# A change to a kernel

A Trainium2 kernel in Tile for eight cores. Each change is traced through the code before it is run; then its result is given, and at the end why.

## The inputs

From the reference program:

~~~python
kernel_name = 'mk_macaron_d1_jaxref_r4_042ac3'
~~~

The reference program's inputs, by name, type and shape, before any split over the cores:

~~~text
L0_attn_x: bfloat16 [8, 1024, 256]
L0_attn_Wq: bfloat16 [256, 256]
L0_attn_bq: bfloat16 [256]
L0_attn_Wk: bfloat16 [256, 64]
L0_attn_bk: bfloat16 [64]
L0_attn_Wv: bfloat16 [256, 64]
L0_attn_bv: bfloat16 [64]
L0_attn_Wc: bfloat16 [64, 64]
L0_attn_We: bfloat16 [64, 64]
L0_attn_Wo: bfloat16 [256, 256]
L0_attn_bo: bfloat16 [256]
L0_attn_gamma: bfloat16 [256]
L0_attn_beta: bfloat16 [256]
L0_ffn_W_r: bfloat16 [256, 256]
L0_ffn_W_k: bfloat16 [256, 256]
L0_ffn_W_v: bfloat16 [256, 256]
L0_ffn_mu_r: bfloat16 [256]
L0_ffn_mu_k: bfloat16 [256]
~~~

## The kernel

This version passes the check below.

~~~python
import numpy as np
import ml_dtypes
from contextlib import ExitStack
from concourse import bass, mybir
AF = mybir.ActivationFunctionType
OP = mybir.AluOpType
BF = mybir.dt.bfloat16
F32 = mybir.dt.float32
STEPS = [(0, 1), (1, 2), (3, 2), (5, 2), (7, 1)]
NS = len(STEPS)
VPEN = 0.1
STEPBIAS = 4.0
LN_EPS = 1e-5
EPS = 1e-6
NEG = -1e30
def input_shard_spec():
    return {"L0_attn_x": (("core_a", "core_b", "hbm"), None, None)}
def _consts():
    k = np.arange(128)
    ident = np.eye(128, dtype=np.float32)
    mneg = np.where(np.arange(64)[None, :] >= (k % 64)[:, None], 0.0, NEG)
    blk = np.tile((k[:, None] // 16 == np.arange(8)[None, :]).astype(np.float32), (1, 4))
    par = ((k[:, None] // 16) % 2 == np.arange(2)[None, :]).astype(np.float32)
    return np.concatenate([ident, mneg, blk, par], axis=1).astype(ml_dtypes.bfloat16)
class Bank:
    def __init__(self, shape, dt):
        self.shape, self.dt, self.t, self.left, self.users, self.slot = shape, dt, None, 0, 0, None
class Op:
    def __init__(self, alts, deps, banks, bias):
        self.alts, self.deps, self.banks, self.bias = alts, deps, banks, bias
        self.succ, self.prio, self.end, self.eng = [], 0.0, None, None
class Graph:
    LAT = 0.2
    def __init__(self):
        self.ops, self.writers, self.readers = [], {}, {}
        self.avail = {}
        self.bias = 0.0
    def add(self, alts, r=(), w=()):
        deps, banks, t0 = set(), [], 0.0
        for k in r:
            deps.update(self.writers.get(k, ()))
            t0 = max(t0, self.avail.get(k, 0.0))
        for k in w:
            deps.update(self.writers.get(k, ()))
            deps.update(self.readers.get(k, ()))
        op = Op(alts, deps, [], self.bias)
        op.t0 = t0
        deps.discard(op)
        for k in list(r) + list(w):
            b = k[0] if isinstance(k, tuple) else k
            if isinstance(b, Bank) and b not in op.banks:
                op.banks.append(b)
                b.left += 1
                b.users += 1
        for k in r:
            self.readers.setdefault(k, []).append(op)
        for k in w:
            self.writers.setdefault(k, []).append(op)
        for d in deps:
            d.succ.append(op)
        self.ops.append(op)
        return op
    def schedule(self, alloc, keep_busy):
        for op in reversed(self.ops):
            op.prio = min(a[1] for a in op.alts) + max([s.prio + self.LAT for s in op.succ], default=0.0)
        for op in self.ops:
            op.rank = op.prio + op.bias
        free = {}
        slots = [0.0] * 8
        busy = [None] * 8
        npend = {op: len(op.deps) for op in self.ops}
        ready = [op for op in self.ops if not op.deps]
        while ready:
            best = None
            cands = []
            for op in ready:
                opens = [b for b in op.banks if b.slot is None]
                ts = 0.0
                if opens:
                    fr = sorted(slots[i] for i in range(8) if busy[i] is None)
                    if len(fr) < len(opens):
                        continue
                    ts = fr[len(opens) - 1] + self.LAT
                choice = None
                for i, (e, c, fn) in enumerate(op.alts):
                    t = max(free.get(e, 0.0), op.t0, ts)
                    for d in op.deps:
                        t = max(t, d.end + (0.0 if d.eng == e == "T" else 0.13 if d.eng == e else self.LAT))
                    sc = t + c + (VPEN if e == "V" else 0.0)
                    if choice is None or sc < choice[0] - 1e-9:
                        choice = (sc, t, i, e, c, fn)
                cands.append((choice[1], op, choice))
            assert cands, "PSUM deadlock"
            lo = min(c[0] for c in cands)
            near = [c for c in cands if c[0] <= lo + 0.12]
            _, op, (_, t, i, e, c, fn) = max(near, key=lambda x: x[1].rank)
            end = t + c
            ready.remove(op)
            for b in op.banks:
                if b.slot is None:
                    b.slot = min((j for j in range(8) if busy[j] is None), key=lambda j: slots[j])
                    busy[b.slot] = b
                    b.t = alloc(b)
            if e == "T" and t - free.get("T", 0.0) > 0.25:
                for b in op.banks:
                    if b.left == b.users and b.dt == F32 and b.shape[0] == 128:
                        keep_busy(b, t - free.get("T", 0.0) - 0.1)
                        break
            fn()
            op.end, op.eng = end, e
            free[e] = end
            for b in op.banks:
                b.left -= 1
                slots[b.slot] = max(slots[b.slot], end)
                if b.left == 0:
                    busy[b.slot] = None
            for s in op.succ:
                npend[s] -= 1
                if npend[s] == 0:
                    ready.append(s)
        assert all(op.end is not None for op in self.ops)
        print("predicted", max(op.end for op in self.ops), free)
def cV(cols, k=1, ptr=0):
    return (cols / 0.96 / k + 65 + 60 * ptr) / 1e3
def cA(cols, psum=True, ap=0):
    return (cols / 1.2 + (50 if psum else 93) + 93 * ap) / 1e3
def cG(cols, cyc=2):
    return (cols * cyc / 1.4 + 185) / 1e3
def cT(cols, n=1):
    return n * max(cols * 0.5, 27) / 1e3
def kernel(tc, ins, outs):
    nc = tc.nc
    V, A, G, T = nc.vector, nc.scalar, nc.gpsimd, nc.tensor
    I = {k.replace("L0_attn_", "").replace("L0_", ""): v for k, v in ins.items()}
    out = outs[0]
    cst = nc.inline_tensor(_consts(), name="consts")
    with ExitStack() as es:
        W = es.enter_context(tc.sbuf_pool(name="w", bufs=1))
        PS = es.enter_context(tc.psum_pool(name="ps", bufs=1))
        gr = Graph()
        cnt = [0]
        def sb(shape, dt=BF):
            cnt[0] += 1
            return W.tile(shape, dt, name=f"t{cnt[0]}")
        def ps(shape, dt=F32):
            return Bank(shape, dt)
        def alloc(b):
            return PS.tile(b.shape, b.dt, tag=f"b{b.slot}", bufs=1, name=f"b{b.slot}")
        def keep_busy(b, gap):
            d = " ".join("abcde"[:len(b.shape) - 1])
            o = b.t[:].rearrange(f"p {d} -> p ({d})")
            n = min(256, int(np.prod(b.shape[1:])))
            for _ in range(int(gap * 1e3 / (n * 0.45))):
                T.matmul(o[:, 0:n], ident, ones[:, 0:n], start=True, stop=True, skip_group_check=True)
        neg1 = W.tile([128, 1], F32, name="neg1")
        V.memset(neg1[:], -1.0)
        xall = W.tile([128, 8, 256], BF, name="xall")
        cs = W.tile([128, 128 + 64 + 32 + 2], BF, name="cs")
        n0 = STEPS[0][1]
        nc.sync.dma_start(out=xall[:, 0:n0], in_=I["x"][0, 0:128 * n0, :].rearrange("(c p) d -> p c d", p=128))
        A.dma_start(out=cs[:], in_=cst[:, :])
        rows = W.tile([8, 128], BF, name="rows")
        V.memset(rows[:], 0.0)
        nc.sync.dma_start(out=rows[0:2, :], in_=I["ffn_mu_r"].rearrange("(j r) -> j r", j=2))
        nc.sync.dma_start(out=rows[2:4, :], in_=I["ffn_mu_k"].rearrange("(j r) -> j r", j=2))
        wn = {}
        for n, e in (("ffn_W_k", A), ("ffn_W_r", A), ("ffn_W_v", nc.sync)):
            t = W.tile([128, 2, 256], BF, name=n)
            e.dma_start(out=t[:], in_=I[n].rearrange("(o p) c -> p o c", p=128))
            wn[n] = t
        nc.sync.dma_start(out=xall[:, n0:8], in_=I["x"][0, 128 * n0:1024, :].rearrange("(c p) d -> p c d", p=128))
        wkv_n = W.tile([128, 2, 2, 64], BF, name="wkv_n")
        nc.sync.dma_start(out=wkv_n[:, 0], in_=I["Wk"].rearrange("(o p) c -> p o c", p=128))
        nc.sync.dma_start(out=wkv_n[:, 1], in_=I["Wv"].rearrange("(o p) c -> p o c", p=128))
        wc = W.tile([64, 64], BF, name="wc")
        we = W.tile([64, 64], BF, name="we")
        nc.sync.dma_start(out=wc[:], in_=I["Wc"][:, :])
        nc.sync.dma_start(out=we[:], in_=I["We"][:, :])
        wq_n = W.tile([128, 2, 256], BF, name="wq_n")
        nc.sync.dma_start(out=wq_n[:], in_=I["Wq"].rearrange("(o p) c -> p o c", p=128))
        wo = W.tile([128, 2, 256], BF, name="wo")
        nc.sync.dma_start(out=wo[:], in_=I["Wo"].rearrange("(o p) c -> p o c", p=128))
        G.dma_start(out=rows[4:5, 0:64], in_=I["bk"].rearrange("(o r) -> o r", o=1))
        G.dma_start(out=rows[5:6, 0:64], in_=I["bv"].rearrange("(o r) -> o r", o=1))
        rz = W.tile([128, 2, 256], BF, name="rz")
        V.memset(rz[:], 0.0)
        V.memset(rz[32:33, 0], 1.0)
        for j in range(2):
            G.dma_start(out=rz[0:1, 0, j * 128:(j + 1) * 128].rearrange("o (g r) -> o g r", g=4),
                        in_=I["bq"].rearrange("(o g j r) -> o j g r", o=1, g=4, j=2)[:, j])
        nc.sync.dma_start(out=rz[0:1, 1, :], in_=I["bo"].rearrange("(o r) -> o r", o=1))
        bc = {}
        for n in ("gamma", "beta"):
            t = W.tile([128, 256], BF, name=n)
            nc.sync.dma_start(out=t[:], in_=I[n].rearrange("(o c) -> o c", o=1).to_broadcast([128, 256]))
            bc[n] = t
        ident = cs[:, 0:128]
        mneg = cs[:, 128:192]
        blk = cs[:, 192:224]
        ones = W.tile([128, 256], BF, name="ones")
        V.memset(ones[:], 1.0)
        par = W.tile([128, 2], F32, name="par")
        warm = W.tile([128, 1], F32, name="warm")
        A.activation(warm[:], neg1[:], AF.Exp)
        xT1 = W.tile([128, 2, 1025], BF, name="xT1")
        xT3 = W.tile([128, 2, 1025], BF, name="xT3")
        V.memset(xT1[:, :, 0:1], 0.0)
        V.memset(xT3[:, :, 0:1], 0.0)
        v1 = W.tile([128, 8, 4, 17], BF, name="v1")
        G.memset(v1[:], 1.0)
        nhalf = W.tile([128, 2], F32, name="nhalf")
        G.memset(nhalf[:], -0.5)
        kft = W.tile([128, 8, 128], BF, name="kft")
        every = [W.tile([128, 8, 256 * STEPS[i][1]], BF, name=f"every{i}") for i in range(NS)]
        gr.avail.update({"x0": 3.5, "cs": 3.6, "mu": 4.5, "ffn_W_k": 4.4, "ffn_W_r": 5.1, "ffn_W_v": 5.8,
                         **{f"x{i}": 6.7 for i in range(1, NS)}, "wkv": 8.0, "wc": 8.7, "we": 9.5, "wq": 10.0, "wo": 11.0,
                         "rows": 5.0, "rz0": 6.0, "rz1": 12.0, "gamma": 12.5, "beta": 13.0})
        vec = W.tile([128, 8], F32, name="vec")
        vecb = W.tile([128, 8], BF, name="vecb")
        omu = W.tile([128, 4], F32, name="omu")
        gr.add([("V", 0.1, lambda: V.tensor_copy(par[:], cs[:, 224:226]))], ["cs"], ["par"])
        b0 = ps([128, 8], BF)
        gr.add([("T", 0.1, lambda: T.transpose(b0.t[:], rows[:], ident[0:8, 0:8]))], ["mu", "cs", "rows"], [b0])
        gr.add([("V", 0.1, lambda: V.tensor_copy(vec[:], b0.t[:]))], [b0], ["vec"])
        gr.add([("V", 0.1, lambda: V.tensor_copy(vecb[:], b0.t[:]))], [b0], ["vecb"])
        gr.add([("V", 0.1, lambda: V.tensor_scalar(omu[:], vec[:, 0:4], -1.0, 1.0, OP.mult, OP.add))], ["vec"], ["omu"])
        mix = {}
        def prep_w(n, off):
            b = ps([128, 2, 256], BF)
            def tr():
                for ct in range(2):
                    for dt in range(2):
                        T.transpose(b.t[:, ct, dt * 128:(dt + 1) * 128], wn[n][:, dt, ct * 128:(ct + 1) * 128], ident)
            gr.add([("T", cT(512), tr)], [n, "cs"], [b])
            if off is None:
                wt = sb([128, 2, 256])
                gr.add([("V", cV(512), lambda: V.tensor_scalar_mul(wt[:], b.t[:], 0.25)),
                        ("A", cA(512), lambda: A.mul(wt[:], b.t[:], 0.25))], [b], [n + "T"])
                mix[n] = wt
                return
            wa, wb = sb([128, 2, 256]), sb([128, 2, 256])
            for ct in range(2):
                for wt, sc, kk in ((wa, vec, off), (wb, omu, off)):
                    gr.add([("V", cV(256, 1, 1), lambda wt=wt, sc=sc, ct=ct: V.tensor_scalar_mul(
                                wt[:, ct], b.t[:, ct], sc[:, off + ct:off + ct + 1])),
                            ("A", cA(256, True, 1), lambda wt=wt, sc=sc, ct=ct: A.activation(
                                wt[:, ct], b.t[:, ct], AF.Copy, scale=sc[:, off + ct:off + ct + 1]))],
                           [b, "vec" if wt is wa else "omu"], [n + "T"])
            mix[n] = (wa, wb)
        prep_w("ffn_W_k", 2)
        prep_w("ffn_W_r", 0)
        prep_w("ffn_W_v", None)
        b1 = ps([64, 5, 128], BF)
        def tr_attn():
            T.transpose(b1.t[:, 0, 0:64], wc[:], ident[0:64, 0:64])
            for kv in range(2):
                for o in range(2):
                    T.transpose(b1.t[:, 1 + 2 * kv + o, :], wkv_n[:, kv, o, :], ident)
        tsb = sb([64, 5, 128])
        gr.add([("T", cT(128, 5), tr_attn)], ["wc", "wkv", "cs"], [b1])
        def cp_attn():
            A.copy(tsb[:, 0, 0:64], b1.t[:, 0, 0:64])
            A.copy(tsb[:, 1:5, :], b1.t[:, 1:5, :])
        gr.add([("A", cA(512) + cA(64), cp_attn)], [b1], ["tsb"])
        b2 = ps([64, 64])
        mrep, mm1 = sb([64, 4, 2, 16]), sb([64, 64])
        gr.add([("T", cT(64), lambda: T.matmul(b2.t[:], tsb[:, 0, 0:64], we[:], start=True, stop=True))],
               ["tsb", "we"], [b2])
        gr.add([("V", cV(128), lambda: V.tensor_copy(
            mrep[:], b2.t[:].rearrange("i (g f) -> i g f", g=4).unsqueeze(2).to_broadcast([64, 4, 2, 16])))], [b2], ["mrep"])
        gr.add([("V", cV(64), lambda: V.tensor_copy(mm1[:], b2.t[:]))], [b2], ["mm1"])
        wkk, wvv = sb([128, 2, 128]), sb([128, 2, 64])
        b3 = ps([128, 2, 192])
        mrf = mrep[:].rearrange("i a b c -> i (a b c)")
        def mm_kv():
            for o in range(2):
                T.matmul(b3.t[:, o, 0:128], tsb[:, 1 + o, :], mrf, start=True, stop=True)
                T.matmul(b3.t[:, o, 128:192], tsb[:, 3 + o, :], mm1[:], start=True, stop=True)
        gr.add([("T", cT(384), mm_kv)], ["tsb", "mrep", "mm1"], [b3])
        gr.add([("V", cV(256), lambda: V.tensor_copy(wkk[:], b3.t[:, :, 0:128]))], [b3], ["wkk"])
        gr.add([("V", cV(128), lambda: V.tensor_copy(wvv[:], b3.t[:, :, 128:192]))], [b3], ["wvv"])
        bvc = sb([64, 128])
        gr.add([("V", cV(128), lambda: V.tensor_copy(bvc[:], vecb[0:64, 5:6].to_broadcast([64, 128])))], ["vecb"], ["bvc"])
        b4 = ps([128, 65])
        def mm_b():
            T.matmul(b4.t[:, 0:64], bvc[:], mm1[:], start=True, stop=True)
            T.matmul(b4.t[:, 64:65], mrf, vecb[0:64, 4:5], start=True, stop=True)
        gr.add([("T", cT(66), mm_b)], ["bvc", "mm1", "mrep", "vecb"], [b4])
        bvv, bk0, bk1 = sb([128, 64], F32), sb([128, 1], F32), sb([128, 1], F32)
        def cp_b():
            V.tensor_copy(bvv[:], b4.t[:, 0:64])
            V.tensor_copy(bk0[:], b4.t[:, 64:65])
            V.tensor_scalar_add(bk1[:], b4.t[:, 64:65], 1.0)
        gr.add([("V", 0.3, cp_b)], [b4], ["bkv"])
        wq = sb([128, 2, 2, 128])
        for j in range(2):
            wqo = wq[:, :, j].rearrange("p o (g r) -> p o g r", g=4)
            wqi = wq_n[:].rearrange("p o (g j r) -> p o j g r", g=4, j=2)[:, :, j]
            gr.add([("G", cG(256, 1), lambda wqo=wqo, wqi=wqi: G.tensor_copy(wqo, wqi)),
                    ("V", cV(256, 2), lambda wqo=wqo, wqi=wqi: V.tensor_copy(wqo, wqi)),
                    ("A", cA(256, False), lambda wqo=wqo, wqi=wqi: A.copy(wqo, wqi))], ["wq"], ["wqp"])
        def stats(src, key, NC, psum=None):
            st, mv, rs = sb([128, NC, 6], F32), sb([128, NC, 2], F32), sb([128, NC], F32)
            for c in range(NC):
                gr.add([("V", cV(256), lambda c=c: V.bn_stats(st[:, c], src()[:, c]))], [(psum, c)] if psum else [key], [(st.name, c)])
            for c in range(NC):
                gr.add([("V", 0.075, lambda c=c: V.bn_aggr(mv[:, c], st[:, c]))], [(st.name, c)], [(mv.name, c)])
            ve = sb([128, NC], F32)
            def g():
                G.tensor_scalar_add(ve[:], mv[:, :, 1], LN_EPS)
                G.tensor_tensor(rs[:], ve[:], nhalf[:, 0:NC], OP.pow)
            gr.add([("G", 0.62 + 0.16 * NC, g)], [(mv.name, c) for c in range(NC)], [rs.name])
            return mv, rs
        def ln(src, key, NC):
            mv, rs = stats(src, key, NC)
            xn = sb([128, NC, 256])
            for c in range(NC):
                gr.add([("V", cV(256, 4, 2), lambda c=c: V.tensor_scalar(
                    xn[:, c], src()[:, c], mv[:, c, 0:1], rs[:, c:c + 1], OP.subtract, OP.mult))],
                    [key, rs.name, (mv.name, c)], [(xn.name, c)])
            return xn
        def to_chan(xn, dst, dkey, NC):
            b = ps([128, 2, 128 * NC], BF)
            def tr(c):
                for o in range(2):
                    T.transpose(b.t[:, o, c * 128:(c + 1) * 128], xn[:, c, o * 128:(o + 1) * 128], ident)
            for c in range(NC):
                gr.add([("T", cT(256), lambda c=c: tr(c))], [(xn.name, c), "cs"], [(b, c)])
            gr.add([("A", cA(256 * NC), lambda: A.copy(dst, b.t[:])),
                    ("V", cV(256 * NC), lambda: V.tensor_copy(dst, b.t[:]))], [(b, c) for c in range(NC)], [dkey])
        def ffn(x, xkey, xT, xTk, s, dst, dkey):
            tile0, NC = STEPS[s]
            t0, N = tile0 * 128, NC * 128
            xn = ln(x, xkey, NC)
            to_chan(xn, xT[:, :, t0 + 1:t0 + N + 1], (xTk, s), NC)
            xk = [(xTk, s)] + ([(xTk, s - 1)] if s else [])
            kb, rb, vb = ps([128, 2, N]), ps([128, NC, 256]), ps([128, NC, 256])
            kr, k2, th, u = sb([128, 2, N]), sb([128, 2, N]), sb([128, NC, 256]), sb([128, NC, 256])
            def mk():
                wa, wb = mix["ffn_W_k"]
                for dt in range(2):
                    n = 0
                    for o in range(2):
                        for w, sh in ((wa, 1), (wb, 0)):
                            T.matmul(kb.t[:, dt], w[:, o, dt * 128:(dt + 1) * 128], xT[:, o, t0 + sh:t0 + sh + N],
                                     start=n == 0, stop=n == 3)
                            n += 1
            gr.add([("T", cT(1024 * NC), mk)], xk + ["ffn_W_kT"], [kb])
            gr.add([("A", cA(256 * NC), lambda: A.activation(kr[:], kb.t[:], AF.Relu)),
                    ("V", cV(256 * NC), lambda: V.tensor_scalar_max(kr[:], kb.t[:], 0.0))], [kb], [kr.name])
            gr.add([("V", cV(256 * NC, 2), lambda: V.tensor_tensor(k2[:], kr[:], kr[:], OP.mult)),
                    ("A", cA(256 * NC, False), lambda: A.activation(k2[:], kr[:], AF.Square)),
                    ("G", cG(256 * NC), lambda: G.tensor_tensor(k2[:], kr[:], kr[:], OP.mult))], [kr.name], [k2.name])
            def mr():
                wa, wb = mix["ffn_W_r"]
                for c in range(NC):
                    n = 0
                    for o in range(2):
                        for w, sh in ((wa, 1), (wb, 0)):
                            T.matmul(rb.t[:, c], xT[:, o, t0 + c * 128 + sh:t0 + c * 128 + sh + 128], w[:, o],
                                     start=n == 0, stop=n == 3)
                            n += 1
            gr.add([("T", cT(1024 * NC), mr)], xk + ["ffn_W_rT"], [rb])
            gr.add([("A", cA(256 * NC), lambda: A.activation(th[:], rb.t[:], AF.Tanh, scale=0.5))], [rb], [th.name])
            def mvv():
                for c in range(NC):
                    for dt in range(2):
                        T.matmul(vb.t[:, c], k2[:, dt, c * 128:(c + 1) * 128], mix["ffn_W_v"][:, dt],
                                 start=dt == 0, stop=dt == 1)
            gr.add([("T", cT(512 * NC), mvv)], [k2.name, "ffn_W_vT"], [vb])
            gr.add([("V", cV(256 * NC), lambda: V.scalar_tensor_tensor(u[:], th[:], 1.0, vb.t[:], OP.add, OP.mult))],
                   [th.name, vb], [u.name])
            gr.add([("V", cV(256 * NC, 2), lambda: V.tensor_tensor(dst, u[:], x(), OP.add)),
                    ("G", cG(256 * NC), lambda: G.tensor_tensor(dst, u[:], x(), OP.add))], [u.name, xkey], [dkey])
        def attn(x1, s):
            tile0, NC = STEPS[s]
            t0, N = tile0 * 128, NC * 128
            xk = ("x1", s)
            x1b = sb([128, NC, 256])
            bb = bc["beta"][:].unsqueeze(1).to_broadcast([128, NC, 256])
            gr.add([("G", cG(256 * NC), lambda: G.tensor_tensor(x1b[:], x1[:], bb, OP.add)),
                    ("V", cV(256 * NC, 2), lambda: V.tensor_tensor(x1b[:], x1[:], bb, OP.add))], [xk, "beta"], [x1b.name])
            xn = ln(lambda: x1[:], xk, NC)
            xT = sb([128, 2, N])
            to_chan(xn, xT[:], xT.name, NC)
            kb = ps([128, N])
            def mk():
                for o in range(2):
                    T.matmul(kb.t[:], wkk[:, o], xT[:, o], start=o == 0, stop=o == 1)
            gr.add([("T", cT(2 * N), mk)], [xT.name, "wkk"], [kb])
            ke, kf, kfm = sb([128, N]), sb([128, N]), sb([128, 2, N])
            gr.add([("A", cA(N, True, 1), lambda: A.activation(ke[:], kb.t[:], AF.Exp, bias=bk0[:]))], [kb, "bkv"], [ke.name])
            gr.add([("V", cV(N, 4), lambda: V.tensor_scalar_min(ke[:], ke[:], 1.0))], [ke.name], [ke.name + "m"])
            gr.add([("V", cV(N, 1, 1), lambda: V.scalar_tensor_tensor(kf[:], kb.t[:], bk1[:], ke[:], OP.add, OP.max))],
                   [kb, ke.name + "m", "bkv"], [kf.name])
            for p in range(2):
                gr.add([("V", cV(N, 4, 1), lambda p=p: V.tensor_scalar_mul(kfm[:, p], kf[:], par[:, p:p + 1])),
                        ("A", cA(N, False, 1), lambda p=p: A.activation(kfm[:, p], kf[:], AF.Copy, scale=par[:, p:p + 1]))],
                       [kf.name, "par"], [kfm.name])
            tbk = ps([128, NC, 128], BF)
            def trk():
                for c in range(NC):
                    T.transpose(tbk.t[:, c], kf[:, c * 128:(c + 1) * 128], ident)
            gr.add([("T", cT(N), trk)], [kf.name], [tbk])
            gr.add([("A", cA(N), lambda: A.copy(kft[:, tile0:tile0 + NC, :], tbk.t[:])),
                    ("V", cV(N), lambda: V.tensor_copy(kft[:, tile0:tile0 + NC, :], tbk.t[:]))], [tbk], [("kft", s)])
            vb = ps([128, NC, 64])
            def mv_():
                for c in range(NC):
                    for o in range(2):
                        T.matmul(vb.t[:, c], xT[:, o, c * 128:(c + 1) * 128], wvv[:, o], start=o == 0, stop=o == 1)
            gr.add([("T", cT(N), mv_)], [xT.name, "wvv"], [vb])
            gr.add([("V", cV(64 * NC), lambda: V.tensor_tensor(
                v1[:, tile0:tile0 + NC, :, 0:16], vb.t[:].rearrange("p c (g d) -> p c g d", g=4),
                bvv[:].rearrange("p (g d) -> p g d", g=4).unsqueeze(1).to_broadcast([128, NC, 4, 16]), OP.add))],
                [vb, "bkv"], [("v1", s)])
            qb = ps([128, 2, N])
            def mq():
                for j in range(2):
                    for o in range(2):
                        T.matmul(qb.t[:, j], wq[:, o, j], xT[:, o],
                                 start=o == 0, stop=False)
                    T.matmul(qb.t[:, j], rz[:, 0, j * 128:(j + 1) * 128], ones[:, 0:N], start=False, stop=True)
            gr.add([("T", cT(6 * N), mq)], [xT.name, "wqp", "rz0"], [qb])
            qe, qf = sb([128, 2, N]), sb([128, 2, N])
            gr.add([("A", cA(256 * NC, True, 1), lambda: A.activation(qe[:], qb.t[:], AF.Exp, bias=neg1[:]))], [qb], [qe.name])
            gr.add([("V", cV(256 * NC), lambda: V.scalar_tensor_tensor(qf[:], qe[:], 1.0, qb.t[:], OP.min, OP.max))],
                   [qb, qe.name], [qf.name])
            sT = sb([128, 4, NC, 2, 2, 64])
            for gp in range(2):
                gs = (2 * gp, 2 * gp + 1)
                sp = {g: ps([128, NC, 2, 2, 64]) for g in gs}
                def sc(gs=gs, sp=sp):
                    for g in gs:
                        T.matmul(sp[g].t[:].rearrange("k c p j q -> k (c p j) q"), ident,
                                 mneg.unsqueeze(1).to_broadcast([128, 4 * NC, 64]), start=True, stop=False, skip_group_check=True)
                    for c in range(NC):
                        for h in range(2):
                            tk = c * 128 + 64 * h
                            for p in range(2):
                                for g in gs:
                                    r = slice(32 * g, 32 * g + 32)
                                    T.matmul(sp[g].t[64 * h:64 * h + 64, c, p], kfm[r, p, tk:tk + 64], qf[r, :, tk:tk + 64],
                                             start=False, stop=True, tile_position=(32 * g, 64 * h), skip_group_check=True)
                gr.add([("T", cT(256 * NC, 2) + cT(128, 8 * NC) + 0.2, sc)], [kfm.name, qf.name, "cs"], [sp[gs[0]], sp[gs[1]]])
                for g in gs:
                    gr.add([("A", cA(256 * NC), lambda g=g, sp=sp: A.activation(sT[:, g], sp[g].t[:], AF.Relu)),
                            ("V", cV(256 * NC), lambda g=g, sp=sp: V.tensor_scalar_max(sT[:, g], sp[g].t[:], 0.0))],
                           [sp[g]], [(sT.name, g)])
            Sb_ = ps([128, 2 * NC, 68])
            def st():
                first = True
                def vv(t, n):
                    return v1[:, t].rearrange("p g d -> p (g d)").unsqueeze(1).to_broadcast([128, n, 68])
                for t in range(tile0):
                    T.matmul(Sb_.t[:], kft[:, t], vv(t, 2 * NC), start=first, stop=False, skip_group_check=True)
                    first = False
                for c in range(1, NC):
                    t = tile0 + c - 1
                    T.matmul(Sb_.t[:, 2 * c:], kft[:, t], vv(t, 2 * (NC - c)), start=first, stop=True, skip_group_check=True)
                    first = False
                for c in range(NC):
                    t = tile0 + c
                    T.matmul(Sb_.t[:, 2 * c + 1], kft[0:64, t], v1[0:64, t].rearrange("p g d -> p (g d)"),
                             start=first, stop=True, tile_position=(0, 0), skip_group_check=True)
                    first = False
            gr.add([("T", cT(136 * NC, tile0 + 1) + 0.2, st)],
                   [("kft", i) for i in range(s + 1)] + [("v1", i) for i in range(s + 1)], [Sb_])
            Sb = sb([128, 2 * NC, 4, 2, 17])
            lo = 0 if s else 1
            nb = 8 * NC - 4 * lo
            def sev():
                V.tensor_tensor(Sb[:, lo:].rearrange("p s g b d -> p (s g) b d"),
                                Sb_.t[:, lo:].rearrange("p s (g d) -> p (s g) d", g=4).unsqueeze(2).to_broadcast([128, nb, 2, 17]),
                                blk[:, 0:2 * nb].rearrange("p (g b) -> p g b", b=2).unsqueeze(3).to_broadcast([128, nb, 2, 17]),
                                OP.mult)
            gr.add([("V", cV(272 * NC), sev)], [Sb_, "cs"], [Sb.name])
            yb = ps([128, NC, 256])
            for c in range(NC):
                ti = tile0 + c
                nm = ps([128, 2, 8, 17])
                def num(c=c, ti=ti, nm=nm):
                    begun = [False, False]
                    for h in range(2):
                        tk = c * 128 + 64 * h
                        if ti or h:
                            for j in range(2):
                                T.matmul(nm.t[64 * h:64 * h + 64, j].rearrange("q h d -> q (h d)"), qf[:, j, tk:tk + 64],
                                         Sb[:, 2 * c + h].rearrange("p a b d -> p (a b d)"),
                                         start=j == 0, stop=False, tile_position=(0, 64 * h), skip_group_check=True)
                            begun[h] = True
                    for j in range(2):
                        for g in range(4):
                            for p in range(2):
                                for h in range(2):
                                    T.matmul(nm.t[64 * h:64 * h + 64, j, 2 * g + p], sT[64 * h:64 * h + 64, g, c, p, j],
                                             v1[64 * h:64 * h + 64, ti, g], start=not begun[h], stop=True,
                                             tile_position=(64 * h, 64 * h), skip_group_check=True)
                                    begun[h] = True
                gr.add([("T", cT(136, 4) + cT(17, 32) + 0.2, num)],
                       [qf.name, Sb.name, ("v1", s)] + [(sT.name, g) for g in range(4)], [nm])
                dn, rc, o_ = sb([128, 2, 8], F32), sb([128, 2, 8], F32), sb([128, 4, 2, 2, 16])
                def den(nm=nm, dn=dn, rc=rc):
                    V.tensor_scalar_add(dn[:], nm.t[:, :, :, 16], EPS)
                    V.reciprocal(rc[:], dn[:])
                gr.add([("V", 0.35, den)], [nm], [rc.name])
                def mo2(nm=nm, rc=rc, o_=o_):
                    for j in range(2):
                        V.tensor_tensor(o_[:, :, j], nm.t[:, j, :, 0:16].rearrange("q (g p) d -> q g p d", g=4),
                                        rc[:, j].rearrange("q (g p) -> q g p", g=4).unsqueeze(3).to_broadcast([128, 4, 2, 16]), OP.mult)
                gr.add([("V", cV(128) * 2, mo2)], [nm, rc.name], [o_.name])
                tb = ps([128, 2, 128], BF)
                def tro(o_=o_, tb=tb):
                    of = o_[:].rearrange("q g j p d -> q (g j p d)")
                    for i in range(2):
                        T.transpose(tb.t[:, i], of[:, i * 128:(i + 1) * 128], ident)
                gr.add([("T", cT(256), tro)], [o_.name], [tb])
                oT = sb([128, 2, 128])
                gr.add([("A", cA(256), lambda tb=tb, oT=oT: A.copy(oT[:], tb.t[:])),
                        ("V", cV(256), lambda tb=tb, oT=oT: V.tensor_copy(oT[:], tb.t[:]))], [tb], [oT.name])
                def my(c=c, oT=oT):
                    for i in range(2):
                        T.matmul(yb.t[:, c], oT[:, i], wo[:, i], start=i == 0, stop=False)
                    T.matmul(yb.t[:, c], ones[:, 0:128], rz[:, 1], start=False, stop=False)
                    T.matmul(yb.t[:, c], ident, xn[:, c], start=False, stop=True)
                gr.add([("T", cT(1024), my)], [oT.name, "wo", "rz1", (xn.name, c)], [(yb, c)])
            mv, rs = stats(lambda: yb.t[:], None, NC, yb)
            nmr, z, zg, x2 = sb([128, NC], F32), sb([128, NC, 256]), sb([128, NC, 256]), sb([128, NC, 256])
            gr.add([("V", 0.1, lambda: V.scalar_tensor_tensor(nmr[:], mv[:, :, 0], -1.0, rs[:], OP.mult, OP.mult))],
                   [rs.name] + [(mv.name, c) for c in range(NC)], [nmr.name])
            for c in range(NC):
                gr.add([("A", cA(256, True, 2), lambda c=c: A.activation(z[:, c], yb.t[:, c], AF.Identity,
                                                                         bias=nmr[:, c:c + 1], scale=rs[:, c:c + 1]))],
                       [(yb, i) for i in range(NC)] + [nmr.name, rs.name], [z.name])
            gb = bc["gamma"][:].unsqueeze(1).to_broadcast([128, NC, 256])
            gr.add([("V", cV(256 * NC, 2), lambda: V.tensor_tensor(zg[:], z[:], gb, OP.mult)),
                    ("G", cG(256 * NC), lambda: G.tensor_tensor(zg[:], z[:], gb, OP.mult))], [z.name, "gamma"], [zg.name])
            gr.add([("V", cV(256 * NC, 2), lambda: V.tensor_tensor(x2[:], zg[:], x1b[:], OP.add)),
                    ("G", cG(256 * NC), lambda: G.tensor_tensor(x2[:], zg[:], x1b[:], OP.add))], [zg.name, x1b.name], [("x2", s)])
            return x2
        outr = out.rearrange("r (c p) d -> p r c d", p=128)
        with tc.collective(replica_groups=[list(range(8))], shared_outs=[e[:] for e in every], sems=NS) as cc:
            for s in range(NS):
                tile0, NC = STEPS[s]
                gr.bias = STEPBIAS * (NS - 1 - s)
                x1, y = sb([128, NC, 256]), sb([128, NC, 256])
                ffn(lambda tile0=tile0, NC=NC: xall[:, tile0:tile0 + NC], f"x{s}", xT1, "xT1", s, x1[:], ("x1", s))
                x2 = attn(x1, s)
                ffn(lambda x2=x2: x2[:], ("x2", s), xT3, "xT3", s, y[:], ("y", s))
                def send(s=s, y=y, tile0=tile0, NC=NC):
                    inc = cc.remote_dma_broadcast_einops(every[s][:], y[:].rearrange("p c d -> p (c d)"),
                                                         remote_sem=cc.sems[s], repeat="R p f -> S p R f")
                    cc.wait_inc(cc.sems[s], inc, acquire=[every[s][:]])
                    for c in range(NC):
                        nc.sync.dma_start(out=outr[:, :, tile0 + c, :], in_=every[s][:, :, c * 256:(c + 1) * 256])
                gr.add([("G", 0.2, send)], [("y", s)], [("sent", s)])
                gr.add([("D", 1.45 * NC + 1.6 * NC, lambda: None)], [("sent", s)], [("out", s)])
            with tc.manual_schedule():
                gr.schedule(alloc, keep_busy)
~~~

## The check

Each version is built for the chip and then run in the instruction-level simulator with its race detector on. The run must end, and the outputs must be finite and agree with the reference within bounds. A version can fail by a data race, a semaphore race, a deadlock, NaN or inf, wrong values, a read of memory that it has not written, or a refusal by the build. The simulator fills memory that was never written with NaN and refuses most reads of bytes that still belong to an earlier tile. Tile gives a tile its slot at its first write; tiles of one tag take their slots in the order in which the code first writes them, while other ready work may be reordered; a deadlock over slots is found when the kernel is built.

## Change 1, to the kernel above

~~~diff
--- before.py
+++ after.py
@@ -12,16 +12,15 @@
 STEPBIAS = 4.0
 LN_EPS = 1e-5
 EPS = 1e-6
-NEG = -1e30
 def input_shard_spec():
     return {"L0_attn_x": (("core_a", "core_b", "hbm"), None, None)}
 def _consts():
     k = np.arange(128)
     ident = np.eye(128, dtype=np.float32)
-    mneg = np.where(np.arange(64)[None, :] >= (k % 64)[:, None], 0.0, NEG)
+    tri = (np.arange(64)[None, :] >= (k % 64)[:, None]).astype(np.float32)
     blk = np.tile((k[:, None] // 16 == np.arange(8)[None, :]).astype(np.float32), (1, 4))
     par = ((k[:, None] // 16) % 2 == np.arange(2)[None, :]).astype(np.float32)
-    return np.concatenate([ident, mneg, blk, par], axis=1).astype(ml_dtypes.bfloat16)
+    return np.concatenate([ident, tri, blk, par], axis=1).astype(ml_dtypes.bfloat16)
 class Bank:
     def __init__(self, shape, dt):
         self.shape, self.dt, self.t, self.left, self.users, self.slot = shape, dt, None, 0, 0, None
@@ -179,23 +178,23 @@
         wq_n = W.tile([128, 2, 256], BF, name="wq_n")
         nc.sync.dma_start(out=wq_n[:], in_=I["Wq"].rearrange("(o p) c -> p o c", p=128))
         wo = W.tile([128, 2, 256], BF, name="wo")
-        nc.sync.dma_start(out=wo[:], in_=I["Wo"].rearrange("(o p) c -> p o c", p=128))
+        for j in range(2):
+            nc.sync.dma_start(out=wo[:, j, :], in_=I["Wo"].rearrange("(g j r) c -> j g r c", g=4, j=2)[j])
         G.dma_start(out=rows[4:5, 0:64], in_=I["bk"].rearrange("(o r) -> o r", o=1))
         G.dma_start(out=rows[5:6, 0:64], in_=I["bv"].rearrange("(o r) -> o r", o=1))
-        rz = W.tile([128, 2, 256], BF, name="rz")
+        rz = W.tile([128, 256], BF, name="rz")
         V.memset(rz[:], 0.0)
-        V.memset(rz[32:33, 0], 1.0)
+        V.memset(rz[32:33], 1.0)
         for j in range(2):
-            G.dma_start(out=rz[0:1, 0, j * 128:(j + 1) * 128].rearrange("o (g r) -> o g r", g=4),
+            G.dma_start(out=rz[0:1, j * 128:(j + 1) * 128].rearrange("o (g r) -> o g r", g=4),
                         in_=I["bq"].rearrange("(o g j r) -> o j g r", o=1, g=4, j=2)[:, j])
-        nc.sync.dma_start(out=rz[0:1, 1, :], in_=I["bo"].rearrange("(o r) -> o r", o=1))
         bc = {}
-        for n in ("gamma", "beta"):
+        for n in ("bo", "beta", "gamma"):
             t = W.tile([128, 256], BF, name=n)
             nc.sync.dma_start(out=t[:], in_=I[n].rearrange("(o c) -> o c", o=1).to_broadcast([128, 256]))
             bc[n] = t
         ident = cs[:, 0:128]
-        mneg = cs[:, 128:192]
+        tri = cs[:, 128:192]
         blk = cs[:, 192:224]
         ones = W.tile([128, 256], BF, name="ones")
         V.memset(ones[:], 1.0)
@@ -208,13 +207,19 @@
         V.memset(xT3[:, :, 0:1], 0.0)
         v1 = W.tile([128, 8, 4, 17], BF, name="v1")
         G.memset(v1[:], 1.0)
+        v1bd = W.tile([128, 16, 4, 2, 17], BF, name="v1bd")
+        G.memset(v1bd[:], 0.0)
+        for p in range(2):
+            G.memset(v1bd[64 * p:64 * p + 64, :, :, p, 16:17], 1.0)
+        bvz = W.tile([128, 64], BF, name="bvz")
+        G.memset(bvz[:], 0.0)
         nhalf = W.tile([128, 2], F32, name="nhalf")
         G.memset(nhalf[:], -0.5)
         kft = W.tile([128, 8, 128], BF, name="kft")
         every = [W.tile([128, 8, 256 * STEPS[i][1]], BF, name=f"every{i}") for i in range(NS)]
         gr.avail.update({"x0": 3.5, "cs": 3.6, "mu": 4.5, "ffn_W_k": 4.4, "ffn_W_r": 5.1, "ffn_W_v": 5.8,
                          **{f"x{i}": 6.7 for i in range(1, NS)}, "wkv": 8.0, "wc": 8.7, "we": 9.5, "wq": 10.0, "wo": 11.0,
-                         "rows": 5.0, "rz0": 6.0, "rz1": 12.0, "gamma": 12.5, "beta": 13.0})
+                         "rows": 5.0, "rz0": 6.0, "bo": 12.5, "beta": 13.2, "gamma": 13.9})
         vec = W.tile([128, 8], F32, name="vec")
         vecb = W.tile([128, 8], BF, name="vecb")
         omu = W.tile([128, 4], F32, name="omu")
@@ -286,12 +291,14 @@
             T.matmul(b4.t[:, 0:64], bvc[:], mm1[:], start=True, stop=True)
             T.matmul(b4.t[:, 64:65], mrf, vecb[0:64, 4:5], start=True, stop=True)
         gr.add([("T", cT(66), mm_b)], ["bvc", "mm1", "mrep", "vecb"], [b4])
-        bvv, bk0, bk1 = sb([128, 64], F32), sb([128, 1], F32), sb([128, 1], F32)
+        bvh, bk0, bk1 = sb([128, 64]), sb([128, 1], F32), sb([128, 1], F32)
         def cp_b():
-            V.tensor_copy(bvv[:], b4.t[:, 0:64])
             V.tensor_copy(bk0[:], b4.t[:, 64:65])
             V.tensor_scalar_add(bk1[:], b4.t[:, 64:65], 1.0)
-        gr.add([("V", 0.3, cp_b)], [b4], ["bkv"])
+            V.tensor_copy(bvh[:], b4.t[:, 0:64])
+            V.tensor_copy(bvz[0:1], bvh[0:1])
+            V.tensor_tensor(bvz[32:33], b4.t[32:33, 0:64], bvh[32:33], OP.subtract)
+        gr.add([("V", 0.6, cp_b)], [b4], ["bkv"])
         wq = sb([128, 2, 2, 128])
         for j in range(2):
             wqo = wq[:, :, j].rearrange("p o (g r) -> p o g r", g=4)
@@ -381,6 +388,12 @@
             gr.add([("G", cG(256 * NC), lambda: G.tensor_tensor(x1b[:], x1[:], bb, OP.add)),
                     ("V", cV(256 * NC, 2), lambda: V.tensor_tensor(x1b[:], x1[:], bb, OP.add))], [xk, "beta"], [x1b.name])
             xn = ln(lambda: x1[:], xk, NC)
+            NB = 2 * NC
+            xnb = sb([128, NC, 256])
+            ob = bc["bo"][:].unsqueeze(1).to_broadcast([128, NC, 256])
+            gr.add([("G", cG(256 * NC), lambda: G.tensor_tensor(xnb[:], xn[:], ob, OP.add)),
+                    ("V", cV(256 * NC, 2), lambda: V.tensor_tensor(xnb[:], xn[:], ob, OP.add))],
+                   [(xn.name, c) for c in range(NC)] + ["bo"], [xnb.name])
             xT = sb([128, 2, N])
             to_chan(xn, xT[:], xT.name, NC)
             kb = ps([128, N])
@@ -388,14 +401,15 @@
                 for o in range(2):
                     T.matmul(kb.t[:], wkk[:, o], xT[:, o], start=o == 0, stop=o == 1)
             gr.add([("T", cT(2 * N), mk)], [xT.name, "wkk"], [kb])
-            ke, kf, kfm = sb([128, N]), sb([128, N]), sb([128, 2, N])
+            ke, kf, kfm = sb([128, N]), sb([128, N]), sb([128, NB, 2, 64])
+            kfb = kf[:].rearrange("p (b k) -> p b k", k=64)
             gr.add([("A", cA(N, True, 1), lambda: A.activation(ke[:], kb.t[:], AF.Exp, bias=bk0[:]))], [kb, "bkv"], [ke.name])
             gr.add([("V", cV(N, 4), lambda: V.tensor_scalar_min(ke[:], ke[:], 1.0))], [ke.name], [ke.name + "m"])
             gr.add([("V", cV(N, 1, 1), lambda: V.scalar_tensor_tensor(kf[:], kb.t[:], bk1[:], ke[:], OP.add, OP.max))],
                    [kb, ke.name + "m", "bkv"], [kf.name])
             for p in range(2):
-                gr.add([("V", cV(N, 4, 1), lambda p=p: V.tensor_scalar_mul(kfm[:, p], kf[:], par[:, p:p + 1])),
-                        ("A", cA(N, False, 1), lambda p=p: A.activation(kfm[:, p], kf[:], AF.Copy, scale=par[:, p:p + 1]))],
+                gr.add([("V", cV(N, 4, 1), lambda p=p: V.tensor_scalar_mul(kfm[:, :, p], kfb, par[:, p:p + 1])),
+                        ("A", cA(N, False, 1), lambda p=p: A.activation(kfm[:, :, p], kfb, AF.Copy, scale=par[:, p:p + 1]))],
                        [kf.name, "par"], [kfm.name])
             tbk = ps([128, NC, 128], BF)
             def trk():
@@ -404,49 +418,63 @@
             gr.add([("T", cT(N), trk)], [kf.name], [tbk])
             gr.add([("A", cA(N), lambda: A.copy(kft[:, tile0:tile0 + NC, :], tbk.t[:])),
                     ("V", cV(N), lambda: V.tensor_copy(kft[:, tile0:tile0 + NC, :], tbk.t[:]))], [tbk], [("kft", s)])
-            vb = ps([128, NC, 64])
+            vb = ps([128, 3 * NC, 64])
             def mv_():
+                T.matmul(vb.t[:].rearrange("p s d -> p s d"), ones[:, 0:128], bvz[:].unsqueeze(1).to_broadcast([128, 3 * NC, 64]),
+                         start=True, stop=False, skip_group_check=True)
                 for c in range(NC):
                     for o in range(2):
-                        T.matmul(vb.t[:, c], xT[:, o, c * 128:(c + 1) * 128], wvv[:, o], start=o == 0, stop=o == 1)
-            gr.add([("T", cT(N), mv_)], [xT.name, "wvv"], [vb])
-            gr.add([("V", cV(64 * NC), lambda: V.tensor_tensor(
-                v1[:, tile0:tile0 + NC, :, 0:16], vb.t[:].rearrange("p c (g d) -> p c g d", g=4),
-                bvv[:].rearrange("p (g d) -> p g d", g=4).unsqueeze(1).to_broadcast([128, NC, 4, 16]), OP.add))],
-                [vb, "bkv"], [("v1", s)])
+                        T.matmul(vb.t[:, c], xT[:, o, c * 128:(c + 1) * 128], wvv[:, o], start=False, stop=o == 1,
+                                 skip_group_check=True)
+                for b in range(NB):
+                    for o in range(2):
+                        for p in range(2):
+                            T.matmul(vb.t[64 * p:64 * p + 64, NC + b], xT[:, o, b * 64:(b + 1) * 64], wvv[:, o], start=False,
+                                     stop=o == 1, tile_position=(0, 64 * p), skip_group_check=True)
+            gr.add([("T", cT(64, 17 * NC) + 0.1, mv_)], [xT.name, "wvv", "bkv"], [vb])
+            def ev(dst, src, cols):
+                return [("A", cA(cols), lambda: A.copy(dst(), src())), ("V", cV(cols), lambda: V.tensor_copy(dst(), src()))]
+            gr.add(ev(lambda: v1[:, tile0:tile0 + NC, :, 0:16], lambda: vb.t[:, 0:NC].rearrange("p c (g d) -> p c g d", g=4), 64 * NC),
+                   [vb], [("v1", s)])
+            for p in range(2):
+                gr.add(ev(lambda p=p: v1bd[64 * p:64 * p + 64, 2 * tile0:2 * tile0 + NB, :, p, 0:16],
+                          lambda p=p: vb.t[64 * p:64 * p + 64, NC:].rearrange("p b (g d) -> p b g d", g=4), 64 * NB),
+                       [vb], [("v1bd", s)])
             qb = ps([128, 2, N])
             def mq():
                 for j in range(2):
                     for o in range(2):
                         T.matmul(qb.t[:, j], wq[:, o, j], xT[:, o],
                                  start=o == 0, stop=False)
-                    T.matmul(qb.t[:, j], rz[:, 0, j * 128:(j + 1) * 128], ones[:, 0:N], start=False, stop=True)
+                    T.matmul(qb.t[:, j], rz[:, j * 128:(j + 1) * 128], ones[:, 0:N], start=False, stop=True)
             gr.add([("T", cT(6 * N), mq)], [xT.name, "wqp", "rz0"], [qb])
-            qe, qf = sb([128, 2, N]), sb([128, 2, N])
+            qe, qf = sb([128, 2, N]), sb([128, NB, 2, 64])
             gr.add([("A", cA(256 * NC, True, 1), lambda: A.activation(qe[:], qb.t[:], AF.Exp, bias=neg1[:]))], [qb], [qe.name])
-            gr.add([("V", cV(256 * NC), lambda: V.scalar_tensor_tensor(qf[:], qe[:], 1.0, qb.t[:], OP.min, OP.max))],
+            gr.add([("V", cV(256 * NC), lambda: V.scalar_tensor_tensor(
+                qf[:].rearrange("p b j q -> p j b q"), qe[:].rearrange("p j (b q) -> p j b q", q=64), 1.0,
+                qb.t[:].rearrange("p j (b q) -> p j b q", q=64), OP.min, OP.max))],
                    [qb, qe.name], [qf.name])
-            sT = sb([128, 4, NC, 2, 2, 64])
+            sT = sb([128, 4, NB, 2, 64])
             for gp in range(2):
                 gs = (2 * gp, 2 * gp + 1)
-                sp = {g: ps([128, NC, 2, 2, 64]) for g in gs}
+                sp = {g: ps([128, NB, 2, 64]) for g in gs}
                 def sc(gs=gs, sp=sp):
-                    for g in gs:
-                        T.matmul(sp[g].t[:].rearrange("k c p j q -> k (c p j) q"), ident,
-                                 mneg.unsqueeze(1).to_broadcast([128, 4 * NC, 64]), start=True, stop=False, skip_group_check=True)
-                    for c in range(NC):
-                        for h in range(2):
-                            tk = c * 128 + 64 * h
-                            for p in range(2):
-                                for g in gs:
-                                    r = slice(32 * g, 32 * g + 32)
-                                    T.matmul(sp[g].t[64 * h:64 * h + 64, c, p], kfm[r, p, tk:tk + 64], qf[r, :, tk:tk + 64],
-                                             start=False, stop=True, tile_position=(32 * g, 64 * h), skip_group_check=True)
-                gr.add([("T", cT(256 * NC, 2) + cT(128, 8 * NC) + 0.2, sc)], [kfm.name, qf.name, "cs"], [sp[gs[0]], sp[gs[1]]])
+                    for b in range(NB):
+                        for g in gs:
+                            r = slice(32 * g, 32 * g + 32)
+                            T.matmul(sp[g].t[:, b], kfm[r, b].rearrange("r p k -> r (p k)"), qf[r, b], start=b == 0, stop=True,
+                                     tile_position=(32 * g, 0), skip_group_check=True)
+                gr.add([("T", cT(128, 2 * NB) + 0.2, sc)], [kfm.name, qf.name], [sp[gs[0]], sp[gs[1]]])
                 for g in gs:
-                    gr.add([("A", cA(256 * NC), lambda g=g, sp=sp: A.activation(sT[:, g], sp[g].t[:], AF.Relu)),
-                            ("V", cV(256 * NC), lambda g=g, sp=sp: V.tensor_scalar_max(sT[:, g], sp[g].t[:], 0.0))],
-                           [sp[g]], [(sT.name, g)])
+                    def tb_():
+                        return tri.unsqueeze(1).to_broadcast([128, 2 * NB, 64])
+                    def sv(g):
+                        return sT[:, g].rearrange("k b j q -> k (b j) q")
+                    gr.add([("A", cA(256 * NC), lambda g=g, sp=sp: A.copy(sT[:, g], sp[g].t[:])),
+                            ("V", cV(256 * NC), lambda g=g, sp=sp: V.tensor_copy(sT[:, g], sp[g].t[:]))], [sp[g]], [(sT.name, g, 0)])
+                    gr.add([("G", cG(256 * NC), lambda g=g: G.tensor_tensor(sv(g), sv(g), tb_(), OP.mult)),
+                            ("V", cV(256 * NC, 2), lambda g=g: V.tensor_tensor(sv(g), sv(g), tb_(), OP.mult))],
+                           [(sT.name, g, 0), "cs"], [(sT.name, g)])
             Sb_ = ps([128, 2 * NC, 68])
             def st():
                 first = True
@@ -480,50 +508,40 @@
                 ti = tile0 + c
                 nm = ps([128, 2, 8, 17])
                 def num(c=c, ti=ti, nm=nm):
-                    begun = [False, False]
+                    first = True
                     for h in range(2):
-                        tk = c * 128 + 64 * h
                         if ti or h:
-                            for j in range(2):
-                                T.matmul(nm.t[64 * h:64 * h + 64, j].rearrange("q h d -> q (h d)"), qf[:, j, tk:tk + 64],
-                                         Sb[:, 2 * c + h].rearrange("p a b d -> p (a b d)"),
-                                         start=j == 0, stop=False, tile_position=(0, 64 * h), skip_group_check=True)
-                            begun[h] = True
-                    for j in range(2):
+                            T.matmul(nm.t[:, h].rearrange("q h d -> q (h d)"), qf[:, 2 * c + h].rearrange("p j q -> p (j q)"),
+                                     Sb[:, 2 * c + h].rearrange("p a b d -> p (a b d)"), start=first, stop=False, skip_group_check=True)
+                            first = False
+                    for h in range(2):
                         for g in range(4):
-                            for p in range(2):
-                                for h in range(2):
-                                    T.matmul(nm.t[64 * h:64 * h + 64, j, 2 * g + p], sT[64 * h:64 * h + 64, g, c, p, j],
-                                             v1[64 * h:64 * h + 64, ti, g], start=not begun[h], stop=True,
-                                             tile_position=(64 * h, 64 * h), skip_group_check=True)
-                                    begun[h] = True
-                gr.add([("T", cT(136, 4) + cT(17, 32) + 0.2, num)],
-                       [qf.name, Sb.name, ("v1", s)] + [(sT.name, g) for g in range(4)], [nm])
-                dn, rc, o_ = sb([128, 2, 8], F32), sb([128, 2, 8], F32), sb([128, 4, 2, 2, 16])
+                            T.matmul(nm.t[:, h, 2 * g:2 * g + 2].rearrange("q p d -> q (p d)"),
+                                     sT[:, g, 2 * c + h].rearrange("k j q -> k (j q)"),
+                                     v1bd[:, 2 * ti + h, g].rearrange("k p d -> k (p d)"), start=False, stop=True, skip_group_check=True)
+                gr.add([("T", cT(136, 2) + cT(60, 8), num)],
+                       [qf.name, Sb.name, ("v1bd", s)] + [(sT.name, g) for g in range(4)], [nm])
+                dn, rc, o_ = sb([128, 2, 8], F32), sb([128, 2, 8], F32), sb([128, 2, 8, 16])
                 def den(nm=nm, dn=dn, rc=rc):
                     V.tensor_scalar_add(dn[:], nm.t[:, :, :, 16], EPS)
                     V.reciprocal(rc[:], dn[:])
                 gr.add([("V", 0.35, den)], [nm], [rc.name])
                 def mo2(nm=nm, rc=rc, o_=o_):
-                    for j in range(2):
-                        V.tensor_tensor(o_[:, :, j], nm.t[:, j, :, 0:16].rearrange("q (g p) d -> q g p d", g=4),
-                                        rc[:, j].rearrange("q (g p) -> q g p", g=4).unsqueeze(3).to_broadcast([128, 4, 2, 16]), OP.mult)
-                gr.add([("V", cV(128) * 2, mo2)], [nm, rc.name], [o_.name])
+                    V.tensor_tensor(o_[:], nm.t[:, :, :, 0:16], rc[:].unsqueeze(3).to_broadcast([128, 2, 8, 16]), OP.mult)
+                gr.add([("V", cV(256), mo2)], [nm, rc.name], [o_.name])
                 tb = ps([128, 2, 128], BF)
                 def tro(o_=o_, tb=tb):
-                    of = o_[:].rearrange("q g j p d -> q (g j p d)")
-                    for i in range(2):
-                        T.transpose(tb.t[:, i], of[:, i * 128:(i + 1) * 128], ident)
+                    for h in range(2):
+                        T.transpose(tb.t[:, h], o_[:, h].rearrange("q a d -> q (a d)"), ident)
                 gr.add([("T", cT(256), tro)], [o_.name], [tb])
-                oT = sb([128, 2, 128])
-                gr.add([("A", cA(256), lambda tb=tb, oT=oT: A.copy(oT[:], tb.t[:])),
-                        ("V", cV(256), lambda tb=tb, oT=oT: V.tensor_copy(oT[:], tb.t[:]))], [tb], [oT.name])
+                oT = sb([128, 2, 2, 64])
+                gr.add([("A", cA(256), lambda tb=tb, oT=oT: A.copy(oT[:].rearrange("p j h q -> p h j q"), tb.t[:].rearrange("p h (j q) -> p h j q", j=2))),
+                        ("V", cV(256), lambda tb=tb, oT=oT: V.tensor_copy(oT[:].rearrange("p j h q -> p h j q"), tb.t[:].rearrange("p h (j q) -> p h j q", j=2)))], [tb], [oT.name])
                 def my(c=c, oT=oT):
-                    for i in range(2):
-                        T.matmul(yb.t[:, c], oT[:, i], wo[:, i], start=i == 0, stop=False)
-                    T.matmul(yb.t[:, c], ones[:, 0:128], rz[:, 1], start=False, stop=False)
-                    T.matmul(yb.t[:, c], ident, xn[:, c], start=False, stop=True)
-                gr.add([("T", cT(1024), my)], [oT.name, "wo", "rz1", (xn.name, c)], [(yb, c)])
+                    for j in range(2):
+                        T.matmul(yb.t[:, c], oT[:, j].rearrange("p h q -> p (h q)"), wo[:, j], start=j == 0, stop=False)
+                    T.matmul(yb.t[:, c], ident, xnb[:, c], start=False, stop=True)
+                gr.add([("T", cT(768), my)], [oT.name, "wo", xnb.name, "cs"], [(yb, c)])
             mv, rs = stats(lambda: yb.t[:], None, NC, yb)
             nmr, z, zg, x2 = sb([128, NC], F32), sb([128, NC, 256]), sb([128, NC, 256]), sb([128, NC, 256])
             gr.add([("V", 0.1, lambda: V.scalar_tensor_tensor(nmr[:], mv[:, :, 0], -1.0, rs[:], OP.mult, OP.mult))],
~~~

### Trace

1. Hunks in order.
 - `_consts`: `mneg` becomes the 0/1 `tri`, at the same columns 128:192.
 - `wo` is loaded by two DMAs with rows regrouped as (g j r). `rz` loses its `bo` half, and `bo` becomes a broadcast tile.
 - `v1bd` [128,16,4,2,17] and `bvz` [128,64] are added.
 - `cp_b` builds `bvh` and `bvz` in place of `bvv`.
 - `xnb` = xn + bo is added.
 - `kfm` becomes [128,NB,2,64].
 - `vb` grows to [128,3*NC,64]; it feeds `v1` and `v1bd`.
 - `qf` becomes [128,NB,2,64].
 - Scores use full-column tiles, a copy and a mask multiply.
 - `num`, `mo2`, `tro`, `oT` and `my` take the new row order (j q).

2. Bias through `bvz`. `G.memset(bvz[:], 0.0)` fills 128 rows. `cp_b` then writes row 0 with bf16(b) and row 32 with `b4.t[32:33, 0:64]` minus `bvh[32:33]`. All rows of `b4[:,0:64]` are equal, because `bvc` repeats one column. A ones stationary sums the 128 rows, giving high part plus residual, which is the bias. The subtract has one PSUM input and one SBUF input, inside the one-PSUM-input limit. `mv_` now lists "bkv", and Tile orders the Pool memset before the Vector writes. Closed.

3. Bank of `vb`. With NC=2 it holds 6*64*4 = 1536 bytes, and the first matmul streams 384 columns; both fit a bank. That matmul has `start=True` and covers all 128 partitions and all columns, so every later `start=False` adds. Do the half-partition writes at `tile_position=(0, 64 * p)` clash? They are K=128, M=64, so they are column tiles at partitions 0 and 64 matching the output starts, with no different row tiles. The data slots are c in 0..NC-1 and NC+b for b in 0..2NC-1: for NC=2, 0,1 and 2..5. Exact fit.

4. `v1bd`. The whole-tile memset gives zeros, then column 16 of diagonal block p gets 1.0 on partitions 64p..64p+63. The evacuation writes columns 0:16 of that block for blocks 2*tile0 .. 2*tile0+NB-1. For s=0 that is 0,1; s=2 (tile0=3) 6..9; s=4 14,15. No byte is unwritten, and `num` depends on ("v1bd", s), which covers the two p copies.

5. Scores. `kfm[r, b]` flattens to (p k) = 128 columns with K=32, and `qf[r, b]` supplies (j q) = 128 columns, so `sp[g].t[:, b]` is [128,128]. NC=2: 4*128*4 = 2048 bytes, one full bank. Does `start=b == 0` lose data? The Trainium skill's PSUM page says `first_mm` clears the bits of the whole bank over the written quadrants and that later writes without it overwrite where clear. At b=0 the clear happens; b=1, b=2 and b=3 touch other columns and overwrite. Nothing is cleared afterwards, so the old base matmul is not needed. The different row tiles 32g write different banks, one `sp` per g.

6. The removed Relu and -1e30. Is any kept score negative? `kf` is max(k+1, min(exp(k),1)), positive, and `par` zeros half the channels; `qf` is max(min(exp(q),1), q+1), positive. Scores are non-negative, so copy times 0/1 equals the old Relu. `tri` [128,64] uses k%64, matching rows (p k), and broadcasts over 2*NB (b j) groups. The Pool alternative reads and writes only SBUF. The key (sT,g,0) precedes (sT,g), and `num` waits on the latter.

7. Layout of `qf`. The write views the output as p j b q, and the input `qe` and `qb` as p j (b q). For NC=1: output steps j 64, b 128, q 1; element (j,b,q) receives input j*128+b*64+q. Values match. Is the operand acceptable? The output has three free dimensions that do not merge, on `scalar_tensor_tensor`; the kernel's `tensor_tensor` calls use three, but its earlier `scalar_tensor_tensor` calls were simpler. The Trainium skill does not say what limit this form has. No printed line refuses it; a residual doubt remains.

8. `num`. First tile, c=0, ti=0: h=0 skips the state term; h=1 starts with `start=True` and writes `nm[:, 1]`. The intra matmuls for h=0 find clear bits and overwrite at g=0..3, each 34 columns, together covering 136. For h=1 they add. Middle tile ti=3: h=0 starts, h=1 has `start=False` on clear bits and overwrites, then all eight add. Last, ti=7, is identical. `Sb[:,0]` for s=0, which `sev` skips with lo=1, is never read. `nm` is 1088 bytes.

9. Product check. lhsT `sT[:, g, 2c+h]` has rows (p k) and columns (j q); rhs has rows (p k) and columns (p d), block diagonal. The result is head (g,j,p) for query q, at `nm[(j q), h, 2g+p]`. Column 16 gives the denominator. The state term uses `Sb` columns (g b d), agreeing with 2g+p.

10. Output side. The transpose of `o_[:, h]` gives partitions (g p d), columns (j q). `oT` permutes to j h q, so `oT[:, j]` is 128 tokens. `wo[:, j, :]` holds rows g,r of (g j r) with r=32, the same channel order as the old (g j p d). Sum over j is correct. `xnb` replaces xn and the `bo` row term.

11. The `wo` DMA. The destination is [128,256] and the source is [4,32,256], both 32768 elements walked in the same order. Would the build reject unequal shapes? Element counts and order agree, the destination steps partitions in dim 0 only, and the last dim is contiguous. The printed lines show no shape comparison; this is a second residual doubt.

12. Space and banks. Per 128-token chunk, about 15.3 KiB of old tiles times 8, plus `every` 32 KiB and about 34 KiB of constants, weights and token buffers, is near 188 KiB. The growth is `v1bd` 4352 bytes, `xnb` 4096 in all and minor items, so about 196 KiB against about 208. PSUM tiles per step keep their number, and each releases after the same kind of readers; `vb` needs "bkv" before opening, which depends only on setup.

13. Forecast. The arithmetic, bits and keys agree throughout. The riskiest new access is the score bank without its base matmul, closed by `start=b == 0` with disjoint columns. What remains is a build refusal over the three-dimension `scalar_tensor_tensor` or the `wo` shapes, neither shown by a line. A pass is expected.

Verdict before the run: it passes the check (chance of passing: 70 in 100).

### Result

The version was refused by the build.

~~~text
AssertionError: scalar_tensor_tensor: out lowers to [[256, 128], [64, 2], [128, 2], [1, 64]], which has 3 free dimensions of more than one element; the compiler back end takes at most two besides the partition dimension (contiguous dimensions merge: slice or rearrange the operand so that they do, or issue one scalar_tensor_tensor per outer index) (the compiler back end: "ScalarTensorTensor instruction requires 2D or 3D inputs")
~~~

## Trying a fix

Step 7 found this. The pairs [64, 2], [128, 2], [1, 64] are j, b, q of the reordered qf output at NC=1; none merge, and scalar_tensor_tensor takes two. The repair is to issue one call per j, keeping the qf layout that scores and num read.

~~~diff
--- before.py
+++ after.py
@@ -451,8 +451,9 @@
             qe, qf = sb([128, 2, N]), sb([128, NB, 2, 64])
             gr.add([("A", cA(256 * NC, True, 1), lambda: A.activation(qe[:], qb.t[:], AF.Exp, bias=neg1[:]))], [qb], [qe.name])
-            gr.add([("V", cV(256 * NC), lambda: V.scalar_tensor_tensor(
-                qf[:].rearrange("p b j q -> p j b q"), qe[:].rearrange("p j (b q) -> p j b q", q=64), 1.0,
-                qb.t[:].rearrange("p j (b q) -> p j b q", q=64), OP.min, OP.max))],
-                   [qb, qe.name], [qf.name])
+            for j in range(2):
+                gr.add([("V", cV(128 * NC), lambda j=j: V.scalar_tensor_tensor(
+                    qf[:, :, j], qe[:, j].rearrange("p (b q) -> p b q", q=64), 1.0,
+                    qb.t[:, j].rearrange("p (b q) -> p b q", q=64), OP.min, OP.max))],
+                       [qb, qe.name], [qf.name])
             sT = sb([128, 4, NB, 2, 64])
             for gp in range(2):
~~~

Each call now writes qf[:, :, j] with free dimensions b and q only, and its inputs merge into one run. Both graph operations write the key qf.name, so scores and num wait for both halves, and qb stays held until the second. No buffer or bank is added. The remaining risk is a fault hidden behind the refusal, such as the three-dimension oT copy or a changed schedule order. Chance of passing: 80 in 100.

The patched version passed the check.

The pass confirms that the operand shape was the fault and that it hid no second one from this check; the patched version was not run on a chip. The patch cures the fault and keeps the new `qf` layout. It gives up the single call per step: `V` issues two, and the shared key `qf.name` puts the second after the first in the graph. One call per block b would also fit.

## Why change 1 failed

The deciding rule comes from the message: `scalar_tensor_tensor` takes at most two free dimensions of more than one element after merging, and adjacent dimensions merge only if the outer step equals the inner step times the inner count. The earlier kernel was protected because it passed `qf[:]`, `qe[:]` and `qb.t[:]` whole and contiguous.

On a chip. The build refuses this version, so no program exists and nothing reaches a chip.

The trace in hindsight. Step 7 reached the right line and listed its steps. It then left the operand as a residual doubt because "No printed line refuses it", and took the three-dimension `tensor_tensor` calls as comfort. A limit belongs to each instruction, and the step itself noted that the earlier `scalar_tensor_tensor` calls were simpler. The whole-tile `qf[:]` of the earlier kernel against the new permuted view was the visible sign: this was the only call of that instruction given an operand that cannot fold to two free dimensions.

Step 13 therefore forecast a pass over an unclosed operand check. The second doubt, in step 11, was no fault: the patched version keeps the `wo` DMAs and builds. Steps 5 and 8, on which the values of the scores and of `num` rest, hold. The SBUF total in step 12 stays an estimate.

To carry over. When a layout change puts a permuted view into `scalar_tensor_tensor`, write each operand's step and count pairs, merge what is contiguous, and require at most two free dimensions of more than one element for that instruction; another instruction's three dimensions prove nothing.
